# A change to a kernel

A Trainium2 kernel in raw Bass. Each change is traced through the code before it is run; then its result is given, and at the end why.

## The inputs

From the reference program:

~~~python
kernel_name = 'mk_sandwich_d2_jaxref_r8_96af5b'
~~~

The reference program's inputs, by name, type and shape:

~~~text
L0_attn_hidden_states: float32 [2, 512, 512]
L0_attn_in_proj_w: float32 [10304, 512]
L0_attn_conv_weight: float32 [6144, 4]
L0_attn_conv_bias: float32 [6144]
L0_attn_dt_bias: float32 [64]
L0_attn_A_log: float32 [64]
L0_attn_D: float32 [64]
L0_attn_norm_weight: float32 [4096]
L0_attn_out_proj_w: float32 [512, 4096]
L0_ffn_gate_t: int32 [1792, 512]
L0_ffn_up_t: int32 [1792, 512]
L0_ffn_down_t: int32 [512, 1792]
L0_ffn_gate_s: float32 [1792]
L0_ffn_up_s: float32 [1792]
L0_ffn_down_s: float32 [512]
L1_attn_Wq: float32 [512, 512]
L1_attn_bq: float32 [512]
L1_attn_Wk: float32 [512, 512]
L1_attn_bk: float32 [512]
L1_attn_Wv: float32 [512, 512]
L1_attn_bv: float32 [512]
L1_attn_Wo: float32 [512, 512]
L1_attn_bo: float32 [512]
L1_ffn_gate_w: float32 [512, 8]
L1_ffn_expert_w: float32 [8, 512, 512]
~~~

## The kernel

This version passes the check below. Parts that the changes do not touch are left out, as marked.

~~~python
import numpy as np
import concourse.bass as bass
from concourse import mybir
from concourse.alu_op_type import AluOpType as ALU
from contextlib import ExitStack
F32 = mybir.dt.float32
F32R = mybir.dt.float32r
BF16 = mybir.dt.bfloat16
I32 = mybir.dt.int32
U32 = mybir.dt.uint32
ACT = mybir.ActivationFunctionType
AX = mybir.AxisListType.X
P = 128
DM = 512
KT = DM // P
NB, L = 2, 512
NT = NB * L // P
CH = L // P
# ... lines 19 to 31 left out
NE = 8
# ... lines 33 to 37 left out
class Count:
    def __init__(self, sem):
        self.sem, self.n = sem, 0
    def inc(self, instruction):
        self.n += 1
        instruction.then_inc(self.sem, 1)
        return self.n
def program(nc, hidden, w_conv, w_gate, w_dt, conv_w, conv_b, dt_bias, A_log, Dskip, norm_w, w_out,
            ff_gu, ff_dn, gate_s, up_s, down_s, wq, wk, bqk, wv, bv, wo, bo, gate_w, expert_w, out):
    ctx = ExitStack()
    with ctx:
# ... lines 49 to 52 left out
        banks = ctx.enter_context(nc.psum_tensor("banks", [P, 8, 512], F32))
        def bk(i):
            return banks[:, i, :]
# ... lines 56 to 71 left out
        after = sb("after", [P, P], F32R)
# ... lines 73 to 170 left out
        rw = sc("rw", [P, KT, NE])
        which = sc("which", [P, NE])
        tilesat = sc("tilesat", [P, NE])
        earlier = sc("earlier", [P, NE, NE])
# ... lines 175 to 201 left out
        lg8 = sd("lg8", [P, NT, NE])
        topi = sd("topi", [P, NT, NE], U32)
# ... lines 204 to 228 left out
        dt_ps, dve_step, dt_act, dt_cum = sem("dt_ps"), sem("dve_step"), sem("dt_act"), sem("dt_cum")
# ... lines 230 to 253 left out
        lg_ps, ch_ready, rank_ps, place_ready, list_ps, list_ready = (sem(s) for s in (
            "lg_ps", "ch_ready", "rank_ps", "place_ready", "list_ps", "list_ready"))
        ew_in = [sem(f"ew_in{n}") for n in range(4)]
        e_hi, e_lo_pool, e_lo_dve = sem("e_hi"), sem("e_lo_pool"), sem("e_lo_dve")
# ... lines 258 to 264 left out
        xnT = yb
# ... lines 266 to 301 left out
            return eng.tensor_tensor(o, full, high.bitcast(F32), ALU.subtract)
        def hid_part(t, q):
            return t[:, q % 2, q // 2 * L:(q // 2 + 1) * L]
        def conv_tiles(s, last):
            if s in (0, 1, 2):
                return (CT + 2 * s, CT + 2 * s + 1)
            if s in (4, 5, 6) and not last:
                return (NB * CT + 2 * (s - 4), NB * CT + 2 * (s - 4) + 1)
            return ()
        CONV_BANKS = (0, 2)
        def gate_of(s, last):
            if s == 0:
                return 0, KT - 1
            if s <= KT:
                return 1, s - 1
            return (0, s - KT - 1) if s < NT and not last else None
        def gate_kept(b, j):
            return sg[:, j, :, :] if b else sg[:, :, j, :]
        def gate_at(i):
            b, t = i // CH % NB, i % CH
            return sg[:, :, t, :] if b else sg[:, t, :, :]
        def kt(ap):
            return ap.rearrange("p (k t) -> p k t", k=KT)
        def at_least(eng, s, n):
            if not isinstance(n, int) or n > 0:
                eng.wait_ge(s, n)
        def conv_made(g, s, last):
            return NB * CT * g + CT + sum(len(conv_tiles(r, last)) for r in range(s))
        def entered(g, i):
            return (CH - 1) * NB * g + (CH - 1) * (i // CH)
        QUADS = AT * NB * 2
        UNITS = 8 * QUADS
        A_AHEAD, B_AHEAD, O_BACK = 6, 10, 12
        def unit(n):
            return n // 8, n % 8 // 2, n % 2
        def scores(n):
            qi = unit(n)[1]
            kw = (qi + 1) * P
            if qi < 2:
                return bk(2 * (n % 2))[:, 0:2 * kw].rearrange("p (j k) -> p j k", j=2)
            return banks[:, 2 * (n % 2):2 * (n % 2) + 2, 0:kw]
        def heads_of(quad):
            b, t, u = quad // 8, quad // 2 % AT, quad % 2
            return b, t * HT + 4 * u
        def pieces(n):
            m, s = n // 16, n % 16
            for w, at in ((0, (0, 1, 2, 3)), (1, (5, 6, 7, 8))):
                if s in at and m + 1 < AT * NB:
                    return m + 1, w, at.index(s)
            return None
        def out_step(n):
            for i, at in enumerate((8 * 8 + 10, 8 * 10 + 10, 8 * 12 + 10, 8 * 14 + 1)):
                if at <= n < at + 5:
                    return i, n - at
            return None, None
        def norm_step(n):
            for i, at in enumerate((8 * 10 + 4, 8 * 12 + 4, 8 * 14 + 4 - 1, 8 * 14 + 8)):
                if n in (at, at + 2, at + 4, at + 6):
                    return i, (n - at) // 2
            return None, None
        TURN_AT = (4, 5, 6, 7, 9, 10, 11, 12)
# ... lines 363 to 369 stand in the diff
            for k in range(KT):
                nc.scalar.copy(ewh[:, e, k, :], eraw[e][:, k, :]).then_inc(e_hi, 1)
        def expert_low(eng, e, k):
            eng.wait_ge(e_hi, KT * E_ORDER.index(e) + k + 1)
            return low(eng, ewl[:, e, k, :], eraw[e][:, k, :], ewh[:, e, k, :])
        SEL = 9 + 4 + 1
        def q_stacked(quad):
            return 16 * 6 * (quad // 2 + 1)
        def k_stacked(quad):
            return 16 * 12 * (quad // 2 + 1)
        def group_steps(eng, step):
            for s in range(NT):
                step(0, s, True, False)
            with eng.Fori(1, G - 1) as g:
                for s in range(NT):
                    step(g, s, False, False)
            for s in range(NT + 2):
                step(G - 1, s, False, True)
        def heads(row):
            return cur[:, row, :].unsqueeze(2).to_broadcast([P, HG, HP])
        @block.sync
        def _(sp):
            for i in range(NT):
                sp.dma_start(x[:, i, :], hidden[i * P:(i + 1) * P, :]).then_inc(x_in, 16)
            sp.dma_start(wdt[:, :, :], w_dt).then_inc(wdt_in, 16)
            sp.dma_start(bcast[:, 0, :], dt_bias.partition_broadcast(P)).then_inc(small_in, 16)
            sp.dma_start(bcast[:, 1, :], A_log.partition_broadcast(P)).then_inc(small_in, 16)
            sp.dma_start(skip_in, Dskip.partition_broadcast(P)).then_inc(small_in, 16)
            sp.dma_start(par[:, :, 0:CT * KC], conv_w).then_inc(small_in, 16)
            sp.dma_start(par[:, :, CT * KC:CT * KC + CT], conv_b).then_inc(small_in, 16)
            sp.dma_start(par[:, :, CT * KC + CT:], norm_w).then_inc(small_in, 16)
            sp.dma_start(conv_stage(0), w_conv[0]).then_inc(wc_in, 16)
            norm_wait(sp, 0, "xn", NT)
            sp.dma_start(gate_stage, w_gate[0]).then_inc(wg_in, 16)
            halves = grownT.rearrange("(g k u) t -> u g k t", k=KT, u=2)
            def grown_load(g, i):
                at_least(sp, yo_used, entered(g, i) + i % CH - 1)
                for u in range(2):
                    sp.dma_start(grown[HP * u:HP * u + HP, :, :],
                                 halves[u][bass.ds(g, 1), :, i * P:(i + 1) * P].rearrange("g k t -> (g k) t").partition_broadcast(HP)
                                 ).then_inc(grown_in, 16)
            sp.wait_ge(dt_act, 7)
            sp.dma_start(grownT.rearrange("h (b t) -> h b t", b=NB), xtok[0:H, :, :]).then_inc(small_in, 16)
            sp.wait_ge(wg_lo, KT)
            sp.dma_start(out_stage, w_out[0]).then_inc(wo_in, 16)
            sp.wait_ge(small_in, 16 * 7)
            with sp.Fori(0, G - 1) as g:
                grown_load(g, 1)
                grown_load(g, 2)
                sp.wait_ge(wo_lo, KT * g + KT)
                sp.dma_start(conv_stage(1), w_conv[bass.ds(g + 1, 1)]).then_inc(wc_in, 16)
                grown_load(g, 3)
                sp.wait_ge(wc_lo, 2 * g + KT + 2)
                sp.wait_ge(wc_lo2, g + 1)
                sp.dma_start(gate_stage, w_gate[bass.ds(g + 1, 1)]).then_inc(wg_in, 16)
                grown_load(g, 5)
                sp.wait_ge(wg_lo, KT * g + 2 * KT)
# ... lines 427 to 455 left out
            if STAGES >= 3:
# ... lines 457 to 462 left out
                sp.dma_start(rw[:, :, :], gate_w).then_inc(wide_in, 16)
# ... lines 464 to 518 left out
        def norm_round(q, n, start=0):
# ... lines 520 to 522 left out
            if q and n < NT:
                tile_done(nc.vector, q, n)
                d.inc(nc.vector.bn_stats(stats[:, 0, n, :], entering(q, n)))
                moments.append((0, n))
            i = n - lag
            if q < STAGES and start <= i < NT:
                nc.vector.wait_ge(x_in, 16 * NT) if q == 0 else norm_wait(nc.vector, q, "x", i + 1)
                d.inc(nc.vector.bn_stats(stats[:, 1, i, :], x[:, i, :]))
# ... lines 531 to 542 left out
            if moments:
                nc.vector.wait_ge(d.sem, at)
                for w, i in moments:
                    at = d.inc(nc.vector.bn_aggr(mv[:, w, i, :], stats[:, w, i, :]))
# ... lines 547 to 550 left out
        ROUNDS = NT + 3
# ... lines 552 to 598 left out
        def _(pool):
# ... lines 600 to 681 left out
            for n in range(NT - 1, ROUNDS):
                norm_pool(1, n)
            if STAGES >= 2:
                norm_wait(pool, 1, "tr", NT)
                pool.memset(acc[:, :, :], 0.0).then_inc(consts, 1)
                if STAGES >= 3:
                    c = Count(sel_ready)
                    def made(instruction):
                        c.inc(instruction)
# ... lines 691 to 710 left out
                        pool.wait_ge(aw_hi, k + 1)
                        low(pool, awl[:, k, :], awr[:, k, :], awh[:, k, :]).then_inc(aw_lo, 1)
                    for w in range(2):
                        pool.wait_ge(aq_hi, w + 1)
                        low(pool, aql[:, w, :, :], aqr[:, w, :, :], aqh[:, w, :, :]).then_inc(aq_lo, 1)
                for n in range(-2, ROUNDS):
                    if n >= 0:
                        norm_pool(2, n)
                    i = n + 2
                    if i < NT:
                        pool.wait_ge(down_added, 4 + NT * (FP - 1) + i + 1)
                        pool.tensor_tensor(acc[:, i, :], acc[:, i, :], dsb[:, :], ALU.mult).then_inc(f_scaled, 1)
            if STAGES >= 3:
                pool.memset(v[:, :, AH * VW:], 0.0).then_inc(sel_ready, 1)
                pool.memset(v[:, :, 0:AH * VW].rearrange("p n (h d) -> p n h d", h=AH)[:, :, :, HD:], 1.0).then_inc(sel_ready, 1)
                pool.wait_ge(sel_ready, SEL + 2)
                pool.memset(qs[3 * 32:P, :, :, :].bitcast(F32), 0.0).then_inc(sel_ready, 1)
                def padded(quad):
                    if quad >= 2:
                        pool.wait_ge(s_ready, 8 * (quad - 1))
                    for p2 in range(2):
                        for r, part in enumerate((qh, qh, ql)):
                            for j in range(2):
                                row, at = 32 * (2 * (quad % 2) + p2) + HD * j, 32 * r + HD * j
                                pool.dma_start(kz[at:at + HD, quad % 2, p2, j, :].bitcast(F32),
                                               part[row:row + HD, quad // 2 % 2, 1, :].bitcast(F32)).then_inc(k_in[quad % 2], 16)
                def weights_low(m):
                    for w in range(2):
                        pool.wait_ge(aq_hi, 2 * m + w + 1)
                        low(pool, aql[:, w, :, :], aqr[:, w, :, :], aqh[:, w, :, :]).then_inc(aq_lo, 1)
                def early_norm(i):
                    norm_wait(pool, 3, "var0", i + 1)
                    pool.tensor_tensor(rs[:, 0, i:i + 1], ve[:, 0, i:i + 1], mhalf[:, 0:1], ALU.pow).then_inc(nsem["rstd0"], 1)
                    norm_wait(pool, 3, "out", i + 1)
                    pool.tensor_tensor(x[:, i, :], x[:, i, :], acc[:, i, :], ALU.add).then_inc(nsem["x"], 1)
                    norm_wait(pool, 3, "var1", i + 1)
                    pool.tensor_tensor(rs[:, 1, i:i + 1], ve[:, 1, i:i + 1], mhalf[:, 0:1], ALU.pow).then_inc(nsem["rstd1"], 1)
                pool.wait_ge(qk_l, 2)
                padded(0)
                pool.wait_ge(sel_ready, SEL + 3)
                weights_low(1)
                for k in range(KT):
                    pool.wait_ge(aw_hi, KT + k + 1)
                    low(pool, awl[:, k, :], awr[:, k, :], awh[:, k, :]).then_inc(aw_lo, 1)
                padded(1)
                for m in range(1, AT * NB):
                    pool.wait_ge(qk_l, 2 * m + 2)
                    padded(2 * m)
                    if m + 1 < AT * NB:
                        weights_low(m + 1)
                    padded(2 * m + 1)
                    if m >= AT + 1:
                        early_norm(m - AT - 1)
                early_norm(CH - 1)
                lows = [(e, k) for e in POOL_LOWS for k in range(KT)]
                for e, k in lows[:KT]:
# ... lines 767 to 775 stand in the diff
                    pool.indirect_dma_start(xg[:, j % GATHERED, :], None, xnd[:, :], bass.IndirectOffsetOnAxis(
                        ap=row_from[:, j:j + 1].bitcast(U32), axis=0)).then_inc(rows_in[j % 4], 16)
                def scatter(j):
                    pool.wait_ge(yb_out, j + 1)
                    if j >= 2:
                        pool.wait_ge(yd_out[j % 2], 16 * (j // 2))
                    pool.indirect_dma_start(yd[:, :], bass.IndirectOffsetOnAxis(ap=row_to[:, j:j + 1].bitcast(U32), axis=0),
                                            yb[:, j % 4, :], None).then_inc(yd_out[j % 2], 16)
                pool.wait_ge(xn_out, 16 * NT)
                pool.wait_ge(list_ready, 2)
                for j in range(GATHERED):
                    gather(j)
                pool.wait_ge(list_ready, 3)
                for j in range(SLOT_TILES):
                    if j + GATHERED < SLOT_TILES:
                        pool.wait_ge(xg_tr, j + 1)
                        gather(j + GATHERED)
                    scatter(j)
                for n in range(ROUNDS):
                    norm_pool(4, n)
        @block.scalar
        def _(act):
            for i in range(NT):
                norm_high(0, i)
                if i == KT - 1:
                    act.wait_ge(wdt_in, 16)
                    nc.scalar.copy(wdth, wdt).then_inc(wdt_hi, 1)
                    act.wait_ge(wc_in, 16)
                if i >= KT - 1 and i < 2 * KT - 1:
                    k = i - KT + 1
                    nc.scalar.copy(wch[:, k, :], conv_stage(0)[:, k, :]).then_inc(wc_hi, 1)
            def first_tap(n, q):
                act.wait_ge(h_ready, n + 1)
                if not (isinstance(n, int) and n < 2):
                    act.wait_ge(xbc_ready, n - 1)
                nc.scalar.activation(tap[:, q % 2, :], bk(CONV_BANKS[q % 2]), ACT.Identity,
                                     bias=parg[:, CT * KC + q:CT * KC + q + 1],
                                     scale=parg[:, KC * q + KC - 1:KC * q + KC]).then_inc(tap0, 1)
            def tanh(n, q):
                act.wait_ge(taps, 3 * n + 3)
                if not (isinstance(n, int) and n < 1):
                    act.wait_ge(xbc_ready, n)
                nc.scalar.activation(th[:, :], tap[:, q % 2, :], ACT.Tanh).then_inc(tanh_ready, 1)
            def gate_tanh(n, bank):
                act.wait_ge(gate_ready, n)
                at_least(act, gate_used, n - 1)
                nc.scalar.activation(gt, bk(bank), ACT.Tanh, scale=0.5).then_inc(tg_ready, 1)
            def weights_high(f):
                act.wait_ge(gu_in, 16 * f + 16)
                for k in range(KT):
                    nc.scalar.copy(gu[:, k, :, :, :], gur[:, k, :, :, :]).then_inc(gu_cast, 1)
            def step(g, s, first, last):
                n0 = NB * CT * g
                tiles = conv_tiles(s, last)
                gate = gate_of(s, last)
                i = s - 2
                if s == 4 and tiles:
# ... lines 833 to 866 left out
                if tiles:
                    first_tap(n0 + tiles[0], tiles[0] % CT)
                    tanh(n0 + tiles[0], tiles[0] % CT)
# ... lines 870 to 874 left out
                if tiles:
                    first_tap(n0 + tiles[1], tiles[1] % CT)
# ... lines 877 to 881 left out
                if tiles:
                    tanh(n0 + tiles[1], tiles[1] % CT)
# ... lines 884 to 912 left out
            act.wait_ge(dve_step, 3)
# ... lines 914 to 975 left out
            if STAGES >= 3:
# ... lines 977 to 1031 left out
                for i in range(CH, TURN_AT[-1] + 1):
# ... lines 1033 to 1038 left out
                    if i in TURN_AT:
                        j = TURN_AT.index(i)
                        norm_wait(act, 3, "tr", j + 1)
                        if j >= 2:
                            act.wait_ge(lg_ps, j - 1)
                        nc.scalar.copy(xnT[:, j % 2, :], bk(2 + j % 2)).then_inc(nsem["hi"], 1)
# ... lines 1045 to 1062 left out
        def _(dve):
# ... lines 1064 to 1093 left out
            d = Count(dve_step)
            def chain(ins):
                d.inc(ins)
                dve.wait_ge(dve_step, d.n)
# ... lines 1098 to 1130 left out
            def step(g, s, first, last):
                n0 = NB * CT * g
                tiles = conv_tiles(s, last)
# ... lines 1134 to 1160 left out
                if s < NT:
                    if s > 0 and not tiles:
# ... lines 1163 to 1167 left out
                if making and (tiles or s == NT):
                    entered_part()
                if tiles:
                    convolve(n0 + tiles[0], tiles[0] % CT)
# ... lines 1172 to 1197 left out
                if tiles:
                    silu(n0 + tiles[0], tiles[0] % CT, tiles[0] // CT % NB)
                    convolve(n0 + tiles[1], tiles[1] % CT)
# ... lines 1201 to 1204 left out
                if tiles:
                    silu(n0 + tiles[1], tiles[1] % CT, tiles[1] // CT % NB)
# ... lines 1207 to 1228 left out
            if STAGES >= 2:
# ... lines 1230 to 1285 left out
                def lows(m, w):
# ... lines 1287 to 1289 left out
                def between(n):
                    if n >= 6:
                        values(n - 6)
                    if n == NT + 2:
                        lows(0, 0)
                norm_vector(2, 3, between)
                lows(0, 1)
                for i in range(NT - 2, NT):
                    values(i)
            if STAGES >= 3:
                def early_moments(w, i, tile):
                    d = norm_steps
                    at = d.inc(nc.vector.bn_stats(stats[:, w, i, :], tile))
                    dve.wait_ge(d.sem, at)
                    at = d.inc(nc.vector.bn_aggr(mv[:, w, i, :], stats[:, w, i, :]))
# ... lines 1305 to 1307 left out
                for n in range(UNITS + O_BACK - 7):
# ... lines 1309 to 1321 left out
                        dve.wait_ge(pv_ps, 2 * quad + 2)
                        if quad:
                            dve.wait_ge(o_tr, quad)
                        nc.vector.tensor_copy(osb[:, :], bk(6)).then_inc(o_out, 1)
                    if n % 8 == O_BACK % 8 and quad >= 0:
                        b, ch = heads_of(quad)
                        back = bk(6).rearrange("p (c h d) -> p c h d", c=CH, h=4)
                        dve.wait_ge(o_tr, quad + 1)
                        if quad:
                            dve.wait_ge(att_ready, quad)
                        nc.vector.reciprocal(prec[:, :, :], back[:, :, :, HD]).then_inc(prec_ready, 1)
                        dve.wait_ge(prec_ready, quad + 1)
                        nc.vector.tensor_tensor(
                            att[:, b * CH:(b + 1) * CH, HD * ch:HD * (ch + 4)].rearrange("p c (h d) -> p c h d", h=4),
                            back[:, :, :, 0:HD],
                            prec[:, :, :].unsqueeze(3).to_broadcast([P, CH, 4, HD]), ALU.mult).then_inc(att_ready, 1)
                    piece = pieces(n) if n < UNITS else None
                    if piece:
                        m, w, part = piece
                        if part == KT - 1:
                            lows(m, w)
                    i, step = out_step(n)
                    if step == 1:
                        dve.wait_ge(at_hi, i + 1)
                        low(nc.vector, attEl[:, :], bk(7), attEh[:, :]).then_inc(at_lo, 1)
                    if step == 4:
                        dve.wait_ge(wide_in, 32)
                        dve.wait_ge(ao_ps, i + 1)
                        nc.vector.tensor_tensor(acc[:, i, :], bk(7), abo[:, :], ALU.add).then_inc(ao_ready, 1)
                    i, step = norm_step(n)
                    if step == 0:
                        tile_done(dve, 3, i)
                        early_moments(0, i, acc[:, i, :])
                    if step == 1:
                        norm_wait(dve, 3, "rstd0", i + 1)
                        nc.vector.tensor_scalar(acc[:, i, :], acc[:, i, :], mv[:, 0, i, 0:1], rs[:, 0, i:i + 1],
                                                ALU.subtract, ALU.mult).then_inc(nsem["out"], 1)
                    if step == 2:
                        norm_wait(dve, 3, "x", i + 1)
                        early_moments(1, i, x[:, i, :])
                    if step == 3:
                        norm_wait(dve, 3, "rstd1", i + 1)
                        nc.vector.tensor_scalar(acc[:, i, :], x[:, i, :], mv[:, 1, i, 0:1], rs[:, 1, i:i + 1],
                                                ALU.subtract, ALU.mult).then_inc(nsem["xn"], 1)
                for i in range(CH, NT + 1):
                    if i < NT:
                        dve.wait_ge(at_hi, i + 1)
                        low(nc.vector, attTl[:, i % 2, :], bk(i % 2), attTh[:, i % 2, :]).then_inc(at_lo, 1)
                    if i > CH:
                        dve.wait_ge(ao_ps, i)
                        nc.vector.tensor_tensor(acc[:, i - 1, :], bk(6 + (i - 1) % 2), abo[:, :], ALU.add).then_inc(ao_ready, 1)
                        norm_round(3, i - 1, CH)
                for n in range(NT, ROUNDS):
                    norm_round(3, n, CH)
                def spread(t, shape, axis):
                    return t.unsqueeze(axis).to_broadcast([P] + shape)
                dve.wait_ge(sel_ready, SEL)
# ... lines 1379 to 1390 stand in the diff
                picks = oh[:, :, :, :].rearrange("p i c e -> p (i c) e")
                chain(nc.vector.tensor_tensor(picks, spread(which[:, :], [NT * TOP, NE], 1), spread(flat, [NT * TOP, NE], 2),
                                              ALU.is_equal))
                nc.vector.tensor_tensor(chosen[:, :, :], oh[:, :, 0, :], oh[:, :, 1, :], ALU.add).then_inc(ch_ready, 1)
                dve.wait_ge(ch_ready, 1)
                nc.vector.tensor_reduce(number[:, :], chosen[:, :, :].rearrange("p i e -> p e i"), AX, ALU.add).then_inc(ch_ready, 1)
                dve.wait_ge(rank_ps, 1)
                chain(nc.vector.tensor_tensor(full[:, 0, :, :], spread(bk(6)[:, 0:NE], [NE, NE], 2), spread(tilesat[:, :], [NE, NE], 1),
                                              ALU.is_gt))
                chain(nc.vector.tensor_reduce(counts[:, 0, :], full[:, 0, :, :], AX, ALU.add))
                chain(nc.vector.tensor_tensor(full[:, 1, :, :], spread(counts[:, 0, :], [NE, NE], 1), earlier[:, :, :], ALU.mult))
                chain(nc.vector.tensor_reduce(counts[:, 1, :], full[:, 1, :, :], AX, ALU.add))
                dve.wait_ge(rank_ps, 2)
                chain(nc.vector.tensor_tensor(ranked, bk(5)[:, 0:NT * NE].rearrange("p (i e) -> p i e", e=NE),
                                              spread(counts[:, 1, :], [NT, NE], 1), ALU.add))
                chain(nc.vector.tensor_tensor(oh[:, :, :, :], oh[:, :, :, :], ranked.unsqueeze(2).to_broadcast([P, NT, TOP, NE]), ALU.mult))
                chain(nc.vector.tensor_reduce(slotf[:, :], picks, AX, ALU.add))
                chain(nc.vector.tensor_scalar(sloti[:, 0, :], slotf[:, :], -1.0, None, ALU.add))
                d.inc(nc.vector.tensor_scalar(sloti[:, 1, :], sloti[:, 0, :], 7, None, ALU.logical_shift_right))
                chain(nc.vector.tensor_scalar(sloti[:, 2, :], sloti[:, 0, :], P - 1, None, ALU.bitwise_and))
                d.inc(nc.vector.tensor_copy(tilef[:, :], sloti[:, 1, :]))
                chain(nc.vector.tensor_copy(lanef[:, :], sloti[:, 2, :]))
                chain(nc.vector.tensor_tensor(intile[:, :, :], spread(tilef[:, :], [NT * TOP, SLOT_TILES], 2),
                                              spread(tileno[:, :], [NT * TOP, SLOT_TILES], 1), ALU.is_equal))
                nc.vector.tensor_scalar(entry[:, :, 0, :], intile[:, :, :], lane[:, 0:1], None, ALU.mult)
                nc.vector.tensor_tensor(entry[:, :, 1, :], intile[:, :, :],
                                        spread(block1[:, :, :].rearrange("p i c -> p (i c)"), [NT * TOP, SLOT_TILES], 2), ALU.mult)
                for n in range(NT * TOP):
                    nc.vector.tensor_scalar(places[:, n, :], lanes[:, :], lanef[:, n:n + 1], None, ALU.is_equal).then_inc(place_ready, 1)
                chain(nc.vector.tensor_tensor(upon[:, :, :], spread(counts[:, 1, :], [SLOT_TILES, NE], 1),
                                              spread(tilerow[:, :], [SLOT_TILES, NE], 2), ALU.is_le))
                chain(nc.vector.tensor_reduce(lt[:, 0, :], upon[:, :, :], AX, ALU.add))
                nc.vector.tensor_scalar(expert_of[:, 0:SLOT_TILES], lt[:, 0, :], -1.0, None, ALU.add).then_inc(list_ready, 1)
                dve.wait_ge(list_ps, 1)
                chain(nc.vector.tensor_copy(listed[:, :, :], bk(7)[:, 0:2 * SLOT_TILES].rearrange("p (a j) -> p a j", a=2)))
                chain(nc.vector.scalar_tensor_tensor(lt[:, 1, :], listed[:, 1, :], float(P), listed[:, 0, :], ALU.mult, ALU.add))
                chain(nc.vector.tensor_scalar(lti[:, :], lt[:, 1, :], float(-P), None, ALU.add))
                nc.vector.tensor_scalar(row_from[:, :], lti[:, :], NB * L - 1, None, ALU.bitwise_and).then_inc(list_ready, 1)
                chain(nc.vector.tensor_scalar(lt[:, 2, :], lt[:, 1, :], 0.0, None, ALU.is_equal))
# ... lines 1430 to 1436 stand in the diff
                nc.vector.tensor_tensor(rt[:, 0, :], lg8[:, :, 1], lg8[:, :, 0], ALU.subtract).then_inc(r_dve, 1)
                for j in range(SLOT_TILES):
                    dve.wait_ge(xg_hi, j + 1)
                    low(nc.vector, xgT[:, j % 2, 1, :], bk(j % 2), xgT[:, j % 2, 0, :]).then_inc(xg_lo, 1)
                    if j == 0:
                        dve.wait_ge(r_act, 1)
                        nc.vector.tensor_scalar(rt[:, 3, :], rt[:, 1, :], 1.0, None, ALU.add).then_inc(r_dve, 1)
                        dve.wait_ge(r_dve, 2)
                        nc.vector.reciprocal(rt[:, 2, :], rt[:, 3, :]).then_inc(r_dve, 1)
                        dve.wait_ge(r_dve, 3)
                        nc.vector.tensor_tensor(rt[:, 3, :], rt[:, 2, :], rt[:, 1, :], ALU.mult).then_inc(r_dve, 1)
                    if 1 <= j <= KT:
                        expert_low(dve, NE - 1, j - 1).then_inc(e_lo_dve, 1)
                dve.wait_ge(r_dve, 4)
                dve.wait_ge(yx_ps, SLOT_TILES)
                for i in range(NT):
                    for c in range(TOP):
                        nc.vector.tensor_scalar(share[:, i, c, :], ident[:, :], rt[:, 2 + c, i:i + 1], None,
                                                ALU.mult).then_inc(share_ready, 1)
                for i in range(NT):
                    norm_round(4, i)
                norm_vector(4, NT)
        @block.tensor
        def _(pe):
            mat = nc.tensor.matmul
            pe.wait_ge(consts, 6)
            norm_tensor(0)
            norm_wait(pe, 0, "lo", NT)
            pe.wait_ge(wdt_lo, 1)
            def convolved(n, q, b):
                ch, tok = slice(q * P, (q + 1) * P), slice(b * L, (b + 1) * L)
                products(bk(CONV_BANKS[q % 2]), [(wch[:, k, ch], wcl[:, k, ch], xTh[:, k, tok], xTl[:, k, tok])
                                                 for k in range(KT)]).then_inc(h_ready, 1)
            def gated(b, j, bank):
                ch, tok = slice(j * P, (j + 1) * P), slice(b * L, (b + 1) * L)
                products(bk(bank), [(wgh[:, k, ch], wgl[:, k, ch], xTh[:, k, tok], xTl[:, k, tok])
                                    for k in range(KT)]).then_inc(gate_ready, 1)
            def half(f, q, first):
                b, ft = q // 2, q % 2
                tok = slice(b * L, (b + 1) * L)
                if not (first and q < 2):
                    pe.wait_ge(hid_f, 4 * f + q - 1)
                for w, done in ((0, gate_ps), (1, up_ps)):
                    for k in range(KT):
                        for part in (xTh, xTl):
                            m = mat(bk(2 * w + ft), gu[:, k, ft, w, :], part[:, k, tok],
                                    start=(k == 0 and part is xTh), stop=(k == KT - 1 and part is xTl))
                    m.then_inc(done, 1)
            def step(g, s, first, last):
                n0 = NB * CT * g
                tiles = conv_tiles(s, last)
                gate = gate_of(s, last)
                if s < NT:
                    tok = slice(s * P, (s + 1) * P)
                    if s % CH == 0:
                        pe.wait_ge(xbc_ready, n0 + CT * (s // CH + 1))
                    if not (first and s == 0):
# ... lines 1494 to 1501 left out
                    mat(bk(5)[:, 0:P], xbc[:, JB, tok], xbc[:, JC, tok], start=True, stop=True).then_inc(gb_ready, 1)
# ... lines 1503 to 1506 left out
                    for w in range(2):
                        for part in range(2):
                            m = mat(bk(2 + w), after[:, :],
# ... lines 1510 to 1512 left out
                if tiles:
# ... lines 1514 to 1518 left out
                    convolved(n0 + tiles[0], tiles[0] % CT, tiles[0] // CT % NB)
                if not (first and s < 2):
# ... lines 1521 to 1525 left out
                    mat(bk(4)[:, 0:1], ysq[:, 0, :], ones[:, 0:1], start=True, stop=True).then_inc(ss_ps, 1)
# ... lines 1527 to 1530 left out
                if not (first and s == 0) and s <= NT:
# ... lines 1532 to 1534 left out
                    if c > 0:
                        pe.wait_ge(state_ready, m0 + c)
                        for j in range(KT):
                            m = mat(bk(6)[:, j * P:(j + 1) * P], state[:, j * P:(j + 1) * P], xbc[:, JC, tok], start=True, stop=True)
# ... lines 1539 to 1542 left out
                    for h in range(HG):
                        m = mat(bk(7)[h % 2 * HP:h % 2 * HP + HP, h // 2 * P:(h // 2 + 1) * P], dtx[:, h * HP:(h + 1) * HP],
                                em[:, i % 2, h, :], start=True, stop=True)
                    m.then_inc(yi_ready, 1)
                    if c < CH - 1:
# ... lines 1548 to 1552 left out
                        mat(bk(6), btok[:, i % 2, :], xdec[:, :], start=True, stop=True).then_inc(st_ready, 1)
                if tiles:
                    pe.wait_ge(m_ready, NT * g + s + 1)
                    convolved(n0 + tiles[1], tiles[1] % CT, tiles[1] // CT % NB)
                if gate:
                    if s == 5:
                        pe.wait_ge(wg_lo, KT * g + 2 * KT)
                    if tiles:
                        pe.wait_ge(taps, 3 * (n0 + tiles[0]) + 3)
# ... lines 1562 to 1590 left out
            pe.wait_ge(dve_step, 9)
            for n, mask in enumerate((after[:, :].bitcast(F32), ones[:, :])):
                mat(bk(3 + n), mask, per[:, 0:NT, :].rearrange("p c h -> p (c h)"), start=True, stop=True).then_inc(dt_cum, 1)
            for b in range(NB):
                for c in range(CH):
                    m = mat(bk(5 + b)[0:H, c * P:(c + 1) * P], per[:, b * CH + c, :], upto[:, :], start=True, stop=True)
# ... lines 1597 to 1606 left out
            if STAGES >= 2:
                def down(f, b):
                    pe.wait_ge(hid_ready, 4 * f + 2 * b + 2)
                    for i in range(b * CH, (b + 1) * CH):
                        pe.wait_ge(down_added, NT * f + i + 1)
                        for k in range(2):
                            for part in (hidh, hidl):
                                m = mat(bk(4 + i % 4), part[:, k, i * P:(i + 1) * P], dn[:, k, :],
# ... lines 1615 to 1652 left out
            if STAGES >= 3:
# ... lines 1654 to 1685 left out
                def weighted(quad, hf):
# ... lines 1687 to 1692 left out
                    for c in range(2 * hf + 2):
                        lo = max(c - 2 * hf, 0)
                        for h in range(4):
                            rows = slice(32 * h, 32 * h + 32)
                            m = mat(bk(6)[rows, (2 * hf + lo) * P:(2 * hf + 2) * P].rearrange("p (c q) -> p c q", q=P),
# ... lines 1698 to 1702 left out
                for n in range(UNITS + O_BACK - 7):
                    if n < UNITS:
# ... lines 1705 to 1711 left out
                        for heads in ((0, 2),) if qi < 2 else ((0, 1), (1, 2)):
                            o, many = scores(n)[:, heads[0]:heads[1], :], heads[1] - heads[0]
                            mat(o, qs[:, quad % 2, p2, qi * P:kw], kz[:, quad % 2, p2, heads[0]:heads[1], 0:kw], start=True, stop=False)
                            m = mat(o[:, :, kw - P:kw], identb[:, :], future[:, :].unsqueeze(1).to_broadcast([P, many, P]),
                                    start=False, stop=True)
                        m.then_inc(s_ready, 1)
                    w = n - 2
                    if 0 <= w < UNITS:
                        pe.wait_ge(exp_ready, w + 1)
                        for j in range(2):
                            if w:
                                pe.wait_ge((pt_a, pt_v)[j], w)
                            for c in range(unit(w)[1] + 1):
                                m = pe.transpose(bk(4 + j)[:, c * P:(c + 1) * P], prob[:, w % 2, j, c * P:(c + 1) * P], ident[:, :])
                            m.then_inc(pt_ps, 1)
                    quad = n // 8
                    if n % 8 == A_AHEAD and quad < QUADS:
                        weighted(quad, 0)
                    quad = n // 8 - 1
                    if n % 8 == B_AHEAD % 8 and quad >= 0:
                        weighted(quad, 1)
                    if n % 8 == O_BACK % 8 and quad >= 0:
                        pe.wait_ge(o_out, quad + 1)
                        for c in range(CH):
                            m = pe.transpose(bk(6)[:, c * P:(c + 1) * P], osb[:, c * P:(c + 1) * P], ident[:, :])
                        m.then_inc(o_tr, 1)
                    piece = pieces(n) if n < UNITS else None
                    if piece:
                        project(*piece)
                    i, step = out_step(n)
                    if step == 0:
                        pe.wait_ge(att_ready, QUADS // 2)
                        pe.wait_ge(qk_l, 2 * (n // 16) + (4 if n // 16 + 1 < AT * NB else 2))
                        at_least(pe, ao_ready, i)
                        for k in range(KT):
                            m = pe.transpose(bk(7)[:, k * P:(k + 1) * P], att[:, i, k * P:(k + 1) * P], ident[:, :])
                        m.then_inc(at_ps, 1)
                    if step in (2, 3):
                        pe.wait_ge(at_lo, i + 1)
                        pe.wait_ge(aw_lo, 2 * KT)
                        m = products(bk(7), [(attEh[:, k * P:(k + 1) * P], attEl[:, k * P:(k + 1) * P], awh[:, k, :], awl[:, k, :])
                                             for k in (2 * step - 4, 2 * step - 3)], first=step == 2, last=step == 3)
                        if step == 3:
                            m.then_inc(ao_ps, 1)
                for i in range(CH, LOGITS_AT[-1] + 1):
                    if i < NT:
                        if i == CH:
                            pe.wait_ge(att_ready, QUADS)
                        if i >= CH + 2:
                            pe.wait_ge(at_lo, i - 1)
                        for k in range(KT):
                            m = pe.transpose(bk(i % 2)[:, k * P:(k + 1) * P], att[:, i, k * P:(k + 1) * P], ident[:, :])
                        m.then_inc(at_ps, 1)
                    if CH < i <= NT:
                        j = i - 1
                        pe.wait_ge(at_lo, j + 1)
                        pe.wait_ge(ao_ready, max(j - 1, CH))
                        cols = [slice(k * P, (k + 1) * P) for k in range(KT)]
                        products(bk(6 + j % 2), [(attTh[:, j % 2, c], attTl[:, j % 2, c], awh[:, k, :], awl[:, k, :])
                                                 for k, c in enumerate(cols)]).then_inc(ao_ps, 1)
                    if i in LOGITS_AT:
                        j = LOGITS_AT.index(i)
                        if j == 0:
                            pe.wait_ge(wide_in, 32)
                        norm_wait(pe, 3, "hi", j + 1)
                        for k in range(KT):
                            m = mat(bk(4)[:, NE * j:NE * j + NE], xnT[:, j % 2, k * P:(k + 1) * P], rw[:, k, :],
                                    start=(k == 0), stop=(k == KT - 1))
                        m.then_inc(lg_ps, 1)
                    if i in TURN_AT:
                        j = TURN_AT.index(i)
                        norm_wait(pe, 3, "xn", j + 1)
                        if j >= 2:
                            norm_wait(pe, 3, "hi", j - 1)
                        for k in range(KT):
                            m = pe.transpose(bk(2 + j % 2)[:, k * P:(k + 1) * P], acc[:, j, k * P:(k + 1) * P], ident[:, :])
                        m.then_inc(nsem["tr"], 1)
                pe.wait_ge(ch_ready, 2)
                pe.wait_ge(ao_ready, NT)
                mat(bk(6)[:, 0:NE], ones[:, :], number[:, :], start=True, stop=True).then_inc(rank_ps, 1)
                mat(bk(5)[:, 0:NT * NE], upto[:, :], chosen[:, :, :].rearrange("p i e -> p (i e)"), start=True, stop=False)
                for i in range(NT - 1):
                    m = mat(bk(5)[:, NE * (i + 1):NT * NE].rearrange("p (i e) -> p i e", e=NE), ones[:, :],
                            chosen[:, i, :].unsqueeze(1).to_broadcast([P, NT - 1 - i, NE]), start=False, stop=(i == NT - 2))
                m.then_inc(rank_ps, 1)
                for n in range(NT * TOP):
                    pe.wait_ge(place_ready, n + 1)
                    m = mat(bk(7)[:, 0:2 * SLOT_TILES], places[:, n, :], entry[:, n, :, :].rearrange("p a j -> p (a j)"),
                            start=(n == 0), stop=(n == NT * TOP - 1))
                m.then_inc(list_ps, 1)
                pe.wait_ge(list_ready, 1)
                _, expert_at = nc.values_load_multi_w_load_instructions(
                    expert_of[0:1, 0:SLOT_TILES], engines=(mybir.EngineType.PE,), min_val=0, max_val=NE - 1,
                    skip_runtime_bounds_check_because="a count of 1 to 8 experts that begin at or before the tile, less 1")
                for j in range(SLOT_TILES + 1):
                    if j < SLOT_TILES:
                        pe.wait_ge(rows_in[j % 4], 16 * (j // 4 + 1))
                        if j >= 2:
                            pe.wait_ge(xg_lo, j - 1)
                        for k in range(KT):
                            m = pe.transpose(bk(j % 2)[:, k * P:(k + 1) * P], xg[:, j % GATHERED, k * P:(k + 1) * P], ident[:, :])
                        m.then_inc(xg_tr, 1)
                    i = j - 1
                    if i >= 0:
                        if i == 0:
                            pe.wait_ge(e_lo_pool, KT * len(POOL_LOWS))
                            pe.wait_ge(e_lo_dve, KT * len(DVE_LOWS))
                        if i == NB * L // P:
                            pe.wait_ge(e_lo_dve, KT * len(DVE_LOWS) + KT)
                        pe.wait_ge(xg_lo, i + 1)
                        if i >= 2:
                            pe.wait_ge(yb_out, i - 1)
                        wh, wl = (t[:, bass.ds(expert_at[i], 1), :, :].rearrange("p e k c -> p (e k) c") for t in (ewh, ewl))
                        products(bk(2 + i % 2), [(xgT[:, i % 2, 0, k * P:(k + 1) * P], xgT[:, i % 2, 1, k * P:(k + 1) * P],
                                                  wh[:, k, :], wl[:, k, :]) for k in range(KT)]).then_inc(yx_ps, 1)
                pe.wait_ge(yb_out, SLOT_TILES)
                for i in range(NT):
                    pe.wait_ge(share_ready, TOP * (i + 1))
                    mates_there(pe, i)
                    for c in range(TOP):
                        m = mat(bk(i), share[:, i, c, :], mates[:, i, c, :], start=(c == 0), stop=(c == TOP - 1))
                    m.then_inc(mixed, 1)
def kernel(**inputs):
    from concourse.bacc import Bacc
    from concourse.bass_utils import run_bass_kernel_spmd
    a = {k: np.asarray(v) for k, v in inputs.items()}
    def rows(w):
# ... lines 1839 to 1883 left out
~~~

## The check

Each version is built for the chip and then run in the instruction-level simulator with its race detector on. The run must end, and the outputs must be finite and agree with the reference within bounds. A version can fail by a data race, a semaphore race, a deadlock, NaN or inf, wrong values, a read of memory that it has not written, or a refusal by the build. The simulator fills memory that was never written with NaN and refuses most reads of bytes that still belong to an earlier tile. The race detector takes semaphore waits and drains, with what follows from them, as order. Queue order serves between TensorE's matmuls and transposes, except in the row-tile case below; on another engine it does not order a compute instruction's write after an earlier compute instruction's read, whatever the distance. It also counts as data races, when nothing orders them, two engines on one PSUM bank and 32-partition quadrant, reads included; two matmuls from different row tiles of one tiling mode into one bank and quadrant; and two Pool instructions in which different Q7 cores both read or both write the same 16 partitions, the cores being counted from each operand's start partition. A wait on an engine's compute instruction covers its earlier compute instructions. Most reads of SBUF or PSUM bytes last written under another tensor's name are refused, padding included.

## Change 1, to the kernel above

~~~diff
--- before.py
+++ after.py
@@ -363,7 +363,7 @@
         LOGITS_AT = (5, 6, 7, 8, 10, 11, 12, 13)
         EARLY, LATE = (2, 3, 4, 5, 6), (0, 1)
         E_ORDER = EARLY + LATE + (NE - 1,)
-        POOL_LOWS, DVE_LOWS = (2, 3, 4, 5, 6), (0, 1)
+        POOL_LOWS, DVE_LOWS = (2, 3), (4, 5, 6, 0, 1)
         def expert_high(e):
             n = E_ORDER.index(e)
             nc.scalar.wait_ge(ew_in[n % 4], 16 * (n // 4) + 16)
@@ -767,9 +767,8 @@
                     expert_low(pool, e, k).then_inc(e_lo_pool, 1)
                 for n in range(CH, ROUNDS):
                     norm_pool(3, n, CH)
-                    expert_low(pool, *lows[n - CH + KT]).then_inc(e_lo_pool, 1)
-                for e, k in lows[KT + ROUNDS - CH:]:
-                    expert_low(pool, e, k).then_inc(e_lo_pool, 1)
+                    if n < 2 * CH:
+                        expert_low(pool, *lows[n - CH + KT]).then_inc(e_lo_pool, 1)
                 def gather(j):
                     if j >= 4:
                         pool.wait_ge(rows_in[j % 4], 16 * (j // 4))
@@ -1379,12 +1378,16 @@
                 chain(nc.vector.tensor_tensor(earlier[:, :, :], spread(which[:, :], [NE, NE], 1), spread(which[:, :], [NE, NE], 2),
                                               ALU.is_lt))
                 chain(nc.vector.tensor_scalar(earlier[:, :, :], earlier[:, :, :], float(P), None, ALU.mult))
-                dve.wait_ge(lg_ps, NT)
-                for i in range(NT):
-                    d.inc(nc.vector.max(lg8[:, i, :], bk(4)[:, NE * i:NE * i + NE]))
-                dve.wait_ge(dve_step, d.n)
-                for i in range(NT):
-                    d.inc(nc.vector.max_index(topi[:, i, :], lg8[:, i, :], bk(4)[:, NE * i:NE * i + NE]))
+                for e in DVE_LOWS[:3]:
+                    for k in range(KT):
+                        expert_low(dve, e, k).then_inc(e_lo_dve, 1)
+                for tiles in (range(NT - 1), range(NT - 1, NT)):
+                    dve.wait_ge(lg_ps, tiles[-1] + 1)
+                    for i in tiles:
+                        d.inc(nc.vector.max(lg8[:, i, :], bk(4)[:, NE * i:NE * i + NE]))
+                    dve.wait_ge(dve_step, d.n)
+                    for i in tiles:
+                        d.inc(nc.vector.max_index(topi[:, i, :], lg8[:, i, :], bk(4)[:, NE * i:NE * i + NE]))
                 dve.wait_ge(dve_step, d.n)
                 chain(nc.vector.tensor_copy(topf[:, :, :], topi[:, :, 0:TOP]))
                 flat = topf[:, :, :].rearrange("p i c -> p (i c)")
@@ -1430,7 +1433,7 @@
                 chain(nc.vector.tensor_tensor(lt[:, 3, :], lt[:, 2, :], unused[:, :], ALU.mult))
                 chain(nc.vector.tensor_tensor(lt[:, 2, :], lt[:, 1, :], lt[:, 3, :], ALU.add))
                 nc.vector.tensor_scalar(row_to[:, :], lt[:, 2, :], float(-P), None, ALU.add).then_inc(list_ready, 1)
-                for e in DVE_LOWS:
+                for e in DVE_LOWS[3:]:
                     for k in range(KT):
                         expert_low(dve, e, k).then_inc(e_lo_dve, 1)
             if STAGES >= 4:
~~~

### Trace

Step 1, the hunks.
- Hunk 1: `POOL_LOWS` shrinks to experts 2 and 3. `DVE_LOWS` grows to (4, 5, 6, 0, 1). It bears on `ewl`, `e_lo_pool`, `e_lo_dve` and every use of the two lengths.
- Hunk 2: the Pool loop over `norm_pool(3, n, CH)` does an expert part only for `n < 2 * CH`. The trailing loop over the remaining `lows` is gone.
- Hunk 3: Vector does twelve expert parts (4, 5, 6) before the router's top-two. The single `dve.wait_ge(lg_ps, NT)` becomes two waits, for tiles 0..6 and then for tile 7. It touches bank 4, `lg8`, `topi`, `lg_ps` and `dve_step`.
- Hunk 4: the later Vector loop covers `DVE_LOWS[3:]`, experts 0 and 1.

Step 2, Pool counts. With P = 128, L = 512 and NB = 2, CH = 4, NT = 8, KT = 4 and ROUNDS = 11. `lows` now has 2 * 4 = 8 entries. `for e, k in lows[:KT]:` takes entries 0..3, expert 2. The loop runs n = 4..10. At n = 4 the index is `n - CH + KT` = 4, at n = 5 it is 5, at n = 7 it is 7, the last entry. At n = 8, 9 and 10 the condition is false, so no index runs past the list. The total is eight increments of `e_lo_pool`, and PE waits for `KT * len(POOL_LOWS)` = 8. The counts agree. The removed trailing loop carried no wait except the one inside `expert_low`.

Step 3, Vector counts. Hunk 3 gives 3 * 4 = 12 increments and hunk 4 gives 2 * 4 = 8, so 20. The expert 7 parts at `1 <= j <= KT` give 4 more, so 24. PE waits at i = 0 for `KT * len(DVE_LOWS)` = 20 and at i = 8 for 24. Both are reached, and all 20 come before the expert 7 parts on Vector's queue. Every expert 0..6 has one writer: 2, 3 on Pool and 4, 5, 6, 0, 1 on Vector.

Step 4, operands of the moved parts. `expert_low` calls `low(eng, ewl[:, e, k, :], eraw[e][:, k, :], ewh[:, e, k, :])`, a subtract on SBUF operands that Vector already does for experts 0 and 1. `eng.wait_ge(e_hi, KT * E_ORDER.index(e) + k + 1)` uses E_ORDER (2, 3, 4, 5, 6, 0, 1, 7). Expert 4 has index 2, so thresholds 9..12; expert 5 has 13..16; expert 6 has 17..20. The increments come from the Scalar copies in `expert_high`, which wait for the load. So `ewh` and, through Scalar's `ew_in` wait, `eraw` are written before Vector reads them.

Step 5, can Vector hang on `e_hi` 20? Scalar must reach expert 6 without needing anything Vector does later. The calls of `expert_high` and the weight loads stand in left-out lines. The printed Scalar loop needs only "tr" and `lg_ps`, which descend from "xn", made by Vector before this place. No cycle appears in the printed lines. What storage `eraw` and `ewl` share, and whether a left-out load waits on `e_lo_pool`, cannot be settled here.

Step 6, the split wait. First trip: `tiles` = range(7), `tiles[-1] + 1` = 7, so Vector waits for `lg_ps` >= 7. It then runs seven `max` instructions that read `bk(4)[:, NE * i:NE * i + NE]` for i = 0..6, columns 0..55 of bank 4. After `dve_step`, seven `max_index` instructions read the same columns. Second trip: `lg_ps` >= 8, columns 56..63.

PE side: `LOGITS_AT` is (5, 6, 7, 8, 10, 11, 12, 13). At i = 12, j = 6 and the last matmul increments `lg_ps` to 7. At i = 13, j = 7, four matmuls write `bk(4)[:, NE * j:NE * j + NE]`, columns 56..63, all 128 partitions, and the last one increments `lg_ps` to 8.

The columns are disjoint, and `start=(k == 0)` clears only bits and no data. So the values of tiles 0..6 are kept. But the bank is the same and so are all four quadrants.

Step 7, does anything order those matmuls against Vector's first fourteen reads? For the matmuls to come after the reads, PE would need a wait on something Vector makes after them. At j = 7 PE waits `norm_wait(pe, 3, "hi", j + 1)`, that is Scalar's eighth copy into `xnT`. That copy waits for "tr" 8 and for `lg_ps` >= 6. "tr" 8 comes from PE at i = 12, behind "xn" 8, which Vector produced in `norm_round(3, ...)` before the whole router section. At i = 13 the attention and turn branches are skipped. The first PE wait on router output, `pe.wait_ge(ch_ready, 2)`, stands after the loop. So PE does not hold tile 7 back for the `max` reads.

For the reads to come after the matmuls, Vector would have to know that `lg_ps` reached 8. Its waits in front are `sel_ready`, its own `dve_step`, `e_hi` up to 20 and `lg_ps` >= 7. `lg_ps` 7 is met by the sixth tile's matmul, which precedes tile 7 on PE's queue and says nothing of its completion. `e_hi` is incremented by Scalar; Scalar's printed waits on `lg_ps` end at `j - 1` = 6 for j = 7. So even an `e_hi` value made after Scalar's last turn does not carry `lg_ps` 8. A left-out wait that carries `lg_ps` 8 to Vector ahead of these reads could close this, and none is printed.

Step 8, what this means on the chip. The PSUM page of the Trainium skill says a TensorE write and a VectorE read in one bank and quadrant at once are a collision, disjoint columns included, and that the guard must go by bank and quadrant and not by address. The check counts the same pair as a data race. Before the change, `dve.wait_ge(lg_ps, NT)` stood ahead of every read of bank 4, so all eight tiles were finished. The change takes exactly that wait away from fourteen reads. The detector works by waits, so twelve long Vector subtracts in front supply no order, however late they make the reads.

Step 9, the rest of hunk 3. `max` of tile i writes `lg8[:, i, :]`, and `max_index` reads it after `dve.wait_ge(dve_step, d.n)`, in both trips. The wait after the loop covers all of `topi` before `topf` is made. The name `tiles` is a local loop variable here. `lg8` and `topi` are written whole, and nothing is left unwritten.

Step 10, weighing. Counts, indices and operands hold, and the printed lines show no hang. The fault met first is the read of bank 4 for tiles 0..6 against PE's unordered tile 7 matmuls in the same bank and quadrants. It lies on every schedule of the detector, since it depends on missing order and not on timing. The values would be expected to be right otherwise. The forecast is a data race, a PSUM bank conflict. The remaining doubt is a left-out wait that might supply the order.

Verdict before the run: it fails with a data race (chance of passing: 8 in 100).

### Result

The version failed with a data race.

~~~text
PsumBankConflict: PSUM bank conflict (core 0): PE WRITE(banks) and the earlier DVE READ(banks) both use PSUM bank 4, partitions 0-31, and nothing orders them: the earlier instruction is DVE instruction #1862 and engine PE is only synchronized with DVE instructions through #1841.
Prior Instruction I-6810 : DVE Max out=[dt.float32@lg8_set+48:[[64, 128], [1, 8]]] in=[dt.float32@banks_set+2096:[[4096, 128], [1, 8]]]  update:S[dve_step]++1
Current Instruction I-12441 :  PE Matmult wait:S[norm_hi]>=32 out=[dt.float32@banks_set+2104:[[4096, 128], [1, 8]]] in=[dt.float32@rw_set:[[32, 128], [1, 8]], dt.float32@yb_set+512:[[2048, 128], [1, 128]]] start_tensor_calc=True stop_tensor_calc=False tile_size=(128, 128) tile_position=(0, 0) 
~~~

## Trying a fix

Steps 6 to 8 found this fault. DVE instruction #1862 is the `max` of tile 6, at `banks_set+2096`; the PE matmul at `banks_set+2104`, behind `norm_hi` >= 32, is tile 7's. Both use bank 4. Giving tile 7 its own bank preserves the split wait.

~~~diff
--- before.py
+++ after.py
@@ -362,4 +362,6 @@
         TURN_AT = (4, 5, 6, 7, 9, 10, 11, 12)
         LOGITS_AT = (5, 6, 7, 8, 10, 11, 12, 13)
+        def tile_logits(j):
+            return bk(4 if j < NT - 1 else 5)[:, NE * j:NE * j + NE]
         EARLY, LATE = (2, 3, 4, 5, 6), (0, 1)
         E_ORDER = EARLY + LATE + (NE - 1,)
@@ -1385,8 +1387,8 @@
                     dve.wait_ge(lg_ps, tiles[-1] + 1)
                     for i in tiles:
-                        d.inc(nc.vector.max(lg8[:, i, :], bk(4)[:, NE * i:NE * i + NE]))
+                        d.inc(nc.vector.max(lg8[:, i, :], tile_logits(i)))
                     dve.wait_ge(dve_step, d.n)
                     for i in tiles:
-                        d.inc(nc.vector.max_index(topi[:, i, :], lg8[:, i, :], bk(4)[:, NE * i:NE * i + NE]))
+                        d.inc(nc.vector.max_index(topi[:, i, :], lg8[:, i, :], tile_logits(i)))
                 dve.wait_ge(dve_step, d.n)
                 chain(nc.vector.tensor_copy(topf[:, :, :], topi[:, :, 0:TOP]))
@@ -1779,5 +1781,5 @@
                         norm_wait(pe, 3, "hi", j + 1)
                         for k in range(KT):
-                            m = mat(bk(4)[:, NE * j:NE * j + NE], xnT[:, j % 2, k * P:(k + 1) * P], rw[:, k, :],
+                            m = mat(tile_logits(j), xnT[:, j % 2, k * P:(k + 1) * P], rw[:, k, :],
                                     start=(k == 0), stop=(k == KT - 1))
                         m.then_inc(lg_ps, 1)
~~~

`lg_ps` >= 7 now covers every write to bank 4 that the first trip reads, and `lg_ps` >= 8 covers bank 5. The attention reads of bank 5 should lie behind `att_ready` and "xn" 8. The rank matmul overwrites bank 5 only after `ch_ready` 2, behind Vector's reads. The risks are a left-out user of bank 5 and a left-out load wait on `e_lo_pool` that the shorter `POOL_LOWS` no longer meets. Chance of passing: 82 in 100.

The patched version passed the check.

The run confirms that tile 7's logits in bank 5 remove the conflict; the patched version was not run on a chip. It cures the fault and keeps the expert split, the early parts and the two-step wait. It costs 8 columns of bank 5, which the rank matmul overwrites later. The forecast's "should lie behind `att_ready`" leaned on left-out lines. The hunks were not tested singly, and no other printed place needs mending.

## Why change 1 failed

The deciding rule is the check's: two engines on one PSUM bank and 32-partition quadrant need an order between them, whatever the columns. The PSUM page of the Trainium skill gives the same rule. In the first kernel `dve.wait_ge(lg_ps, NT)` stood before every read of the logits.

A chip can be harmed: that page measures an error and mostly wrong data when a TensorE write and a VectorE read overlap in one bank and quadrant. Whether they overlap here was not run.

The trace in hindsight. Steps 6 and 7 decided it, and the message confirms the pair.

Step 7 has one wrong ordinal. It says "`lg_ps` 7 is met by the sixth tile's matmul"; at j = 6 that is the seventh tile's, since j = 0 already gives 1. The argument stands.

Step 5, and the doubt at the end of steps 7 and 10, rested on left-out lines. The failing result settles that no unseen wait orders the pair. The patched version keeps the same expert split, so in the simulator the counts and the early `e_hi` waits are met and the run ends. No second fault showed.

To carry over. When one wait for a whole group of matmuls is split so that early results are read sooner, check whether the later matmuls write the same PSUM bank and quadrants, even in other columns, and whether any wait orders them against the early reads.
